# A change to a kernel

A Trainium2 kernel in raw Bass. Each change is traced through the code before it is run; then its result is given, and at the end why.

## The inputs

The reference program's inputs, by name, type and shape:

~~~text
x: float32 [3125, 256]
src: int32 [50000]
dst: int32 [50000]
edge_attr_64: float32 [50000, 64]
edge_weight: float32 [50000]
L0_gnn_W: float32 [512, 256]
L0_gnn_b: float32 [256]
L0_mix_wq: float32 [256, 256]
L0_mix_wk: float32 [256, 256]
L0_mix_wv: float32 [256, 256]
L0_mix_wo: float32 [256, 256]
L0_mix_bo: float32 [256]
L0_mix_ln_k_g: float32 [64]
L0_mix_ln_k_b: float32 [64]
L0_mix_ln_v_g: float32 [64]
L0_mix_ln_v_b: float32 [64]
L0_ffn_router_w: float32 [32, 256]
L0_ffn_router_b: float32 [32]
L0_ffn_W1: float32 [32, 256, 64]
L0_ffn_b1: float32 [32, 64]
L0_ffn_W2: float32 [32, 64, 256]
L0_ffn_b2: float32 [32, 256]
L1_gnn_W1: float32 [256, 256]
L1_gnn_b1: float32 [256]
L1_gnn_W2: float32 [256, 256]
L1_gnn_b2: float32 [256]
L1_gnn_W3: float32 [256, 256]
L1_gnn_b3: float32 [256]
L1_mix_t: float32 [4]
L1_mix_w_qkv: float32 [256, 384]
L1_mix_mem_kv: float32 [2, 4, 32, 4]
L1_mix_w_out: float32 [128, 256]
L1_mix_b_out: float32 [256]
L1_mix_g_out: float32 [256]
L1_mix_g_pre: float32 [256]
L1_ffn_attention_mask: float32 [8, 1, 1, 128]
L1_ffn_wr: float32 [256, 1]
L1_ffn_br: float32 [1]
L1_ffn_w1: float32 [256, 1024]
L1_ffn_b1: float32 [1024]
L1_ffn_w2: float32 [1024, 256]
L1_ffn_b2: float32 [256]
L2_gnn_eps: float32 []
L2_gnn_ee_w1: float32 [64, 256]
L2_gnn_ee_b1: float32 [256]
L2_gnn_ee_w2: float32 [256, 256]
L2_gnn_ee_b2: float32 [256]
L2_gnn_w1: float32 [256, 1024]
L2_gnn_b1: float32 [1024]
L2_gnn_g1: float32 [1024]
L2_gnn_be1: float32 [1024]
L2_gnn_w2: float32 [1024, 1024]
L2_gnn_b2: float32 [1024]
L2_gnn_g2: float32 [1024]
L2_gnn_be2: float32 [1024]
L2_gnn_w3: float32 [1024, 256]
L2_gnn_b3: float32 [256]
L2_gnn_bn_g: float32 [256]
L2_gnn_bn_b: float32 [256]
L2_mix_wq: float32 [256, 256]
L2_mix_bq: float32 [256]
L2_mix_wk: float32 [256, 256]
L2_mix_bk: float32 [256]
L2_mix_wv: float32 [256, 256]
L2_mix_bv: float32 [256]
L2_mix_wo: float32 [256, 256]
L2_mix_bo: float32 [256]
L2_ffn_sW1: float32 [256, 256]
L2_ffn_sb1: float32 [256]
L2_ffn_sW2: float32 [256, 128]
L2_ffn_sb2: float32 [128]
L2_ffn_sW3: float32 [128, 256]
L2_ffn_sb3: float32 [256]
L2_ffn_eW1: float32 [4, 256, 128]
L2_ffn_eb1: float32 [4, 128]
L2_ffn_eW2: float32 [4, 128, 64]
L2_ffn_eb2: float32 [4, 64]
L2_ffn_eW3: float32 [4, 64, 256]
L2_ffn_eb3: float32 [4, 256]
L2_ffn_gW: float32 [256, 4]
L2_ffn_gb: float32 [4]
L3_gnn_W_l: float32 [256, 256]
L3_gnn_b_l: float32 [256]
L3_gnn_W_r: float32 [256, 256]
L3_gnn_gamma: float32 [256]
L3_gnn_beta: float32 [256]
L3_mix_Wq: float32 [256, 256]
L3_mix_Wkv: float32 [512, 256]
L3_mix_Wproj: float32 [256, 256]
L3_mix_bproj: float32 [256]
L3_ffn_gate_w: float32 [256, 16]
L3_ffn_gate_b: float32 [16]
L3_ffn_w1: float32 [16, 256, 512]
L3_ffn_b1: float32 [16, 512]
L3_ffn_w2: float32 [16, 512, 256]
L3_ffn_b2: float32 [16, 256]
L3_ffn_gamma: float32 [256]
L3_ffn_beta: float32 [256]
~~~

## The kernel

This version passes the check below. Parts that the changes do not touch are left out, as marked.

~~~python
from contextlib import ExitStack
import numpy as np
import concourse.bass as bass
from concourse import mybir
F32, BF16, I32, I16 = mybir.dt.float32, mybir.dt.bfloat16, mybir.dt.int32, mybir.dt.int16
ALU = mybir.AluOpType
ACT = mybir.ActivationFunctionType
AX = mybir.AxisListType.X
NODES, D = 3125, 256
T, R = 25, 125
EDGES, CH = 50000, 128
BLK = 8
# ... lines 13 to 21 left out
XCT = 270
TABLES = 4
TABLE_ROWS = NODES + CH + -(NODES + CH) % 128
FIVE = 5
# ... lines 26 to 47 left out
    def sb(self, name, shape, dt=F32):
        return self.stack.enter_context(self.nc.sbuf_tensor(f"{self.name}_{name}", shape, dt))
    def ps(self, name, shape, dt=F32):
        return self.stack.enter_context(self.nc.psum_tensor(f"{self.name}_{name}", shape, dt))
    def sem(self, name):
        self.sems.append(self.nc.alloc_semaphore(f"{self.name}_{name}"))
        return self.sems[-1]
    def block(self):
        return self.stack.enter_context(self.nc.Block())
# ... lines 57 to 92 left out
        first, room, beyond = s.sb("first", [R, 6]), s.sb("room", [R, 5]), s.sb("beyond", [R, 5])
        whole = s.sb("whole", [R, 5], I32)
        most, before, coef = s.sb("most", [R, 1]), s.sb("before", [R, 2]), s.sb("coef", [R, 2, 7])
# ... lines 96 to 118 left out
        block = s.block()
        @block.sync
        def _(sp):
            sp.dma_start(coarse[:], d["coarse"].broadcast_to((CH, NB // FINE))).then_inc(last_in, 16)
            sp.wait_ge(cleared, 1)
            for b in range(TABLES):
                sp.dma_start(k["support_dram"][b].rearrange("(p a) n -> p a n", p=128),
                             k["zero_rows"][:].unsqueeze(1).broadcast_to((CH, TABLE_ROWS // 128, D))).then_inc(k["zeroed"], 16)
            sp.dma_start(k["x_all"], d["x"]).then_inc(k["x_in"], 16)
# ... lines 128 to 233 left out
                dve.tensor_scalar(since[:, n, :], at["steps"], before[:, n:n + 1], None, ALU.is_ge)
                dve.tensor_scalar(tile_since[:, n, :], at["steps"][0:T, :], tile_before[:, n:n + 1], None, ALU.is_ge)
            dve.drain()
            for n in range(2):
                dve.tensor_tensor(since[:, 2 + n, :], since[:, n, :], at["steps"], ALU.mult)
                dve.tensor_tensor(tile_since[:, 2 + n, :], tile_since[:, n, :], at["steps"][0:T, :], ALU.mult)
# ... lines 240 to 323 left out
def edges_and_counts(nc, d, k):
    LOTS = ((0, 6), (6, 6), (12, 5))
    SETS = ((0, 4, 2), (4, 4, 4), (8, 4, 7), (12, 4, 9), (16, 3, 12), (19, 3, 14), (22, 3, 16))
    NL, NS, RING, ROWS, STORED = len(LOTS), len(SETS), 6, 8, 5
# ... lines 328 to 332 left out
    with Stage(nc, "edge") as s:
# ... lines 334 to 349 left out
        S = [s.sb(f"S{b}", [CH, D])[:] for b in range(3)] + [flat_qkv[:, n * D:(n + 1) * D] for n in range(3)] + [k["fold"][:, n, :] for n in range(2)]
# ... lines 351 to 359 left out
            s.sem, ("loaded", "setup", "row_free", "lot_ready", "to_ready", "set_ready",
                    "P_ready", "P_kept", "hid_ready", "hid_kept", "S_ready", "S_kept", "sum_ready", "sum_kept", "ct_ready",
                    "ct_kept"))
# ... lines 363 to 365 left out
        block = s.block()
# ... lines 367 to 428 left out
        def _(dve):
# ... lines 430 to 435 left out
            def lot(t, l):
# ... lines 437 to 552 left out
def rest_of_edges(nc, d, k):
    with Stage(nc, "rest") as s:
# ... lines 555 to 575 left out
        (loaded, setup, fetched, made, P_ready, P_kept, hid_kept, S_ready, S_kept, sum_ready, added, to_ready, hots, ct_ready,
         ct_kept, landed, stored, started, done) = map(
            s.sem, ("loaded", "setup", "fetched", "made", "P_ready", "P_kept", "hid_kept", "S_ready", "S_kept", "sum_ready",
                    "added", "to_ready", "hots", "ct_ready", "ct_kept", "landed", "stored", "started", "done"))
        block = s.block()
# ... lines 581 to 587 left out
        def _(sp):
# ... lines 589 to 593 left out
            def body(i):
# ... lines 595 to 598 left out
                sp.dma_start(hid_sum[:].unsqueeze(1), k["hid_dram"][:, bass.ds(tile, 1), :]).then_inc(fetched, 16)
                sp.dma_start(src_row[:], d["src_row"][:, bass.ds(visit, CH)].broadcast_to((CH, CH))).then_inc(fetched, 16)
# ... lines 601 to 611 left out
                sp.dma_start(k["hid_dram"][:, bass.ds(tile, 1), :], hid_sum[:].unsqueeze(1)).then_inc(stored, 16)
# ... lines 613 to 634 left out
        def _(dve):
# ... lines 636 to 640 left out
            def body(i):
# ... lines 642 to 668 left out
                dve.drain().then_inc(made, 1)
# ... lines 670 to 713 left out
        def _(act):
            act.wait_ge(setup, 1)
            def body(i):
                act.wait_ge(P_ready, 2 * i + 2)
                settle(act, started)
                act.activation(P[:], P_ps[:, 0:CH], ACT.Copy).then_inc(P_kept, 1)
# ... lines 720 to 722 left out
                act.activation(S[:], S_ps[:, 0:D], ACT.Copy).then_inc(S_kept, 1)
            every(act, body)
        @block.tensor
        def _(pe):
            pe.wait_ge(loaded, 112)
            pe.wait_ge(setup, 1)
            def body(i):
                tile = listed(pe, i, 1, 6, T - 1)
                pe.wait_ge(fetched, 256 * i + 256)
                pe.wait_ge(made, i + 1)
                settle(pe, started)
                pe.matmul(P_ps[:, 0:CH], to_dst[:], same[:], start=True, stop=True).then_inc(P_ready, 1)
                pe.matmul(hid_ps[:, 0:D], attr[:], w1[:], start=True, stop=True).then_inc(P_ready, 1)
                pe.wait_ge(P_kept, i + 1)
                settle(pe, started)
                pe.matmul(S_ps[:, 0:D], P[:], k["xn"][:, bass.ds(tile, 1), :].rearrange("p a n -> p (a n)"), start=True,
                          stop=True).then_inc(S_ready, 1)
                pe.wait_ge(hid_kept, i + 1)
                settle(pe, started)
                pe.matmul(sum_ps[:, 0:D + 1], to_dst[:], hidden[:], start=True, stop=True).then_inc(sum_ready, 1)
                pe.wait_ge(hots, i + 1)
                settle(pe, started)
                for l in range(5):
                    to = ct_ps[:, l * R:(l + 1) * R] if l < 4 else ct_ps4[:, 0:R]
                    for x in range(2):
                        counted = pe.matmul(to, place[:, 2 * l + x, :], onehot[:, 2 * l + x, :], start=(x == 0), stop=(x == 1),
# ... lines 749 to 758 stand in the diff
        def _(sp):
            for b in range(FIVE):
                sp.dma_start(first[b], k["ct_dram"][b]).then_inc(first_in, 16)
    return first, first_in
def aggregate(nc, d, k, name, x3, first, first_in, source, factor=None, gcn=None):
    times = 3 if gcn else 1
    A, x, wide = k["A"], k["x"], D + 2
    with Stage(nc, name) as s:
        flat_B = k["B_all"].rearrange("p t n -> p (t n)").bitcast(BF16)
        ct = [flat_B[:, b * T * CH:(b + 1) * T * CH] for b in range(FIVE - 1)] + [s.sb("ct", [CH, T * CH], BF16)[:]]
        rest = [s.sb(f"rest{b}", [R, D]) for b in range(3)]
        acc = [s.ps(f"acc{b}", [CH, 512]) for b in range(FIVE)]
        based, one, rest_one, two, parts, over = map(s.sem, ("based", "one", "rest_one", "two", "parts", "over"))
        acc_ready, acc_free = ([s.sem(f"{n}{a}") for a in range(times)] for n in ("acc_ready", "acc_free"))
        ct_in = [[s.sem(f"ct_in{a}{b}") for b in range(FIVE)] for a in range(times)]
        rows_of = A if gcn else source
        if gcn:
            tail = k["xnT"][:].rearrange("p c n -> p (c n)")[:, 3 * T * CH // 2:]
            w3, mid = (tail[:, n * 2 * D:(n + 1) * 2 * D].rearrange("p (c n) -> p c n", c=2) for n in range(2))
            w1t, w2t = k["fold"], k["w_qkv"][:, :, 0:D]
# ... lines 779 to 785 left out
        block = s.block()
# ... lines 787 to 792 left out
        def _(sp):
# ... lines 794 to 796 left out
            for a in range(times):
                if a:
                    sp.wait_ge(over, a)
                for b in range(FIVE):
                    sp.dma_start(ct[b], k["ct_dram"][FIVE + b]).then_inc(ct_in[a][b], 16)
                count = sp.value_load(k["sizes"][0:1, 3:4], min_val=T // FIVE - 2, max_val=(T + XCT) // FIVE - 2)
                with sp.Fori(0, count) as i:
                    for b in range(FIVE):
                        sp.wait_ge(acc_ready[a], FIVE * i + (FIVE + b + 1))
                        sp.dma_start(ct[b], k["ct_dram"][bass.ds(FIVE * i + (2 * FIVE + b), 1)].rearrange("a p n -> (a p) n")
                                     ).then_inc(ct_in[a][b], 16)
        @block.scalar
        def _(act):
            def second(a, t):
                act.wait_ge(rest_one, T * a + t + 1)
                act.activation(x3[:, t, 1, 0:D], rest[t % 3][:], ACT.Copy).then_inc(two, 1)
            if gcn:
                act.wait_ge(mul, 1)
                for n in range(2):
                    act.activation(mid[:, n, :], w_ps[n][:, 0:D], ACT.Copy).then_inc(kept, 1)
                act.wait_ge(mul, 2)
                for n in range(2):
                    act.activation(gcn[:, n, :], w_ps[n][:, 0:D], ACT.Copy).then_inc(kept, 1)
                act.wait_ge(mul, 3)
                for n, to in enumerate((u1, u2)):
                    act.activation(to, w_ps[n][0:R, 0:D], ACT.Copy).then_inc(kept, 1)
            for a in range(times):
                for t in range(T):
                    if gcn:
                        act.wait_ge(based, T * a + t + 1)
                    act.activation(x3[:, t, 0, 0:D], rows_of[:, t, :], ACT.Copy).then_inc(one, 1)
# ... lines 828 to 831 left out
        def _(dve):
            def base(a, t):
                if gcn:
                    column = (k["dinv"] if a == 0 else dinv2)[:, t:t + 1]
                    dve.tensor_scalar(A[:, t, :], (source if a == 0 else A)[:, t, :], column, None, ALU.mult).then_inc(based, 1)
# ... lines 837 to 840 left out
            def last_part(a, t):
                dve.wait_ge(two, T * a + t + 1)
                dve.tensor_tensor(x3[:, t, 2, 0:D], rest[t % 3][:], x3[:, t, 1, 0:D], ALU.subtract).then_inc(parts, 1)
# ... lines 844 to 896 left out
        def _(pe):
# ... lines 898 to 913 left out
            pe.wait_ge(first_in, 16 * FIVE)
            for a in range(times):
                n = D + 1 if gcn and a < 2 else D
                def products(b, counts, src):
                    for part in range(3):
                        last = pe.matmul(acc[b][:, 0:n], counts[0:R, src * CH:(src + 1) * CH], x3[:, src, part, 0:n],
                                         start=(src == 0 and part == 0), stop=(src == T - 1 and part == 2))
                    return last
                for src in range(T):
                    pe.wait_ge(parts, T * a + src + 1)
# ... lines 924 to 934 left out
def gcn_linear(nc, d, k, name, w):
    A, x, RING = k["A"], k["x"], 3
    with Stage(nc, name) as s:
        xt = [s.sb(f"xt{b}", [128, 2, R]) for b in range(RING)]
        pt = [s.ps(f"pt{b}", [128, 2, 256]) for b in range(RING)]
        out = [s.ps(f"out{b}", [R, 512]) for b in range(RING)]
        scaled, turned, xt_ready, out_ready, out_free = map(s.sem, ("scaled", "turned", "xt_ready", "out_ready", "out_free"))
        block = s.block()
        @block.scalar
        def _(act):
            for t in range(T):
                act.wait_ge(turned, t + 1)
                if t >= RING:
                    act.wait_ge(out_ready, t - RING + 1)
                act.activation(xt[t % RING][:], pt[t % RING][:, :, 0:R], ACT.Copy).then_inc(xt_ready, 1)
        @block.tensor
        def _(pe):
            def turn(t):
                pe.wait_ge(scaled, t + 1)
                if t >= RING:
                    pe.wait_ge(xt_ready, t - RING + 1)
                for c in range(2):
                    last = pe.transpose(pt[t % RING][:, c, 0:R], A[:, t, c * 128:(c + 1) * 128], k["ident"][0:R, 0:R])
                last.then_inc(turned, 1)
# ... lines 959 to 970 left out
        def _(dve):
            def scale(t):
# ... lines 973 to 980 left out
def row_stats(nc, d, k, name, source, kind, width=D):
    with Stage(nc, name) as s:
        stats = s.sb("stats", [R, T, 6])
        mv = s.sb("mv", [R, T, 2])
        rv, root = s.sb("rv", [R, T, 1]), s.sb("root", [R, T, 1])
        squares = [s.sb(f"squares{b}", [R, 1, width]) for b in range(2)]
        var_ready, root_ready = s.sem("var_ready"), s.sem("root_ready")
        block = s.block()
        @block.vector
        def _(dve):
            if kind == "norm":
                def square(t, b):
# ... lines 993 to 1017 left out
        def _(act):
            act.wait_ge(var_ready, 1)
            act.activation(root[:], rv[:], ACT.Sqrt).then_inc(root_ready, 1)
def norm_turn(nc, d, k, name, source, rows_to, rms=False, x_in=None):
    LOT = 5
    LOTS = T // LOT
    with Stage(nc, name) as s:
        stats, mv = s.sb("stats", [R, T, 6]), s.sb("mv", [R, T, 2])
        rv, root = s.sb("rv", [R, T, 2]), s.sb("root", [R, T, 2])
# ... lines 1027 to 1029 left out
        pt = [s.ps(f"pt{b}", [128, 2, 256]) for b in range(4)]
        var_ready, root_ready, scaled, rows_ready, xr_ready, turned, pt_free = map(
            s.sem, ("var_ready", "root_ready", "scaled", "rows_ready", "xr_ready", "turned", "pt_free"))
        block = s.block()
        def lot(i):
            return slice(i * LOT, (i + 1) * LOT)
        @block.vector
        def _(dve):
# ... lines 1038 to 1047 left out
            def scales(i):
# ... lines 1049 to 1052 left out
                    dve.tensor_tensor(rv[:, lot(i), 1:2], root[:, lot(i), 1:2], k["scale"][:, lot(i), :], ALU.mult)
# ... lines 1054 to 1058 left out
                    dve.tensor_tensor(turn_scale[:, lot(i), :], rv[:, lot(i), 0:1], k["scale"][:, lot(i), :], ALU.mult)
# ... lines 1060 to 1064 left out
            def columns(i):
                for t in range(i * LOT, (i + 1) * LOT):
                    dve.wait_ge(turned, t + 1)
                    dve.tensor_copy(k["xnT"][:, :, t * R:(t + 1) * R], pt[t % 4][:, :, 0:R]).then_inc(pt_free, 1)
# ... lines 1069 to 1080 left out
        def _(act):
            for i in range(LOTS):
# ... lines 1083 to 1085 left out
                for t in range(i * LOT, (i + 1) * LOT):
                    act.activation(rows_to[:, t, :], source[:, t, :], ACT.Identity, bias=k["shift"][:, t, :],
                                   scale=k["scale"][:, t, :]).then_inc(rows_ready, 1)
                    if rms:
                        if t >= 4:
                            act.wait_ge(turned, t - 3)
                        act.activation(xr[t % 4][:], source[:, t, :], ACT.Identity, bias=turn_shift[:, t, :],
                                       scale=turn_scale[:, t, :]).then_inc(xr_ready, 1)
# ... lines 1094 to 1103 left out
def row_chain(nc, d, k, name, fetched=None, unit=None, affine=None, turn=None, project=None, out=None):
    LOT, RING, OUTS = 5, 5, 3
    LOTS = T // LOT
    x, xn = k["x"], k["xn"]
# ... lines 1108 to 1112 left out
            gain_s, shift_s = s.sb("gain", [R, D]), s.sb("shift", [R, D])
# ... lines 1114 to 1119 left out
                s.sb(n, [R, T, m]) for n, m in (("stats", 6), ("mv", 2), ("rv", 2), ("root", 2), ("scale", 1), ("shift_n", 1),
                                                ("turn_scale", 1), ("turn_shift", 1)))
# ... lines 1122 to 1130 left out
            s.sem, ("loaded", "unit_rooted", "unit_scaled", "unit_ready", "a_var_ready", "a_rooted", "a_scaled", "a_ready", "based",
                    "x_ready", "var_ready", "rooted", "scaled", "rows_ready", "xr_ready", "turned", "pt_free", "out_ready", "out_free",
                    "stored"))
        total = 16 * (2 * bool(affine) + 2 * bool(project))
        each = 2 if rms else 1
        block = s.block()
        def lot(i):
            return slice(i * LOT, (i + 1) * LOT)
        def tiles_of(i):
            return range(i * LOT, (i + 1) * LOT)
        def steps(*parts):
            for step in range(LOTS + max(lag for lag, _ in parts)):
                for lag, part in parts:
                    if 0 <= step - lag < LOTS:
                        part(step - lag)
# ... lines 1146 to 1245 left out
            def columns(i):
                for t in tiles_of(i):
                    dve.wait_ge(turned, t + 1)
                    dve.tensor_copy(k["xnT"][:, :, t * R:(t + 1) * R], pt[t % RING][:, :, 0:R]).then_inc(pt_free, 1)
# ... lines 1250 to 1301 left out
            def columns(i):
                for t in tiles_of(i):
                    act.wait_ge(turned, t + 1)
                    act.activation(k["xnT"][:, :, t * R:(t + 1) * R], pt[t % RING][:, :, 0:R], ACT.Copy).then_inc(pt_free, 1)
# ... lines 1306 to 1347 left out
def ln_sums(nc, d, k, name, wkv, heads):
    hd, G, LOT, RING = D // heads, 2 * heads, 3, 6
    lots = [(a, min(LOT, T - a)) for a in range(0, T, LOT)]
    FEW = 5
    with Stage(nc, name) as s:
        w, mean = s.sb("w", [128, 2, 2 * D]), s.sb("mean", [128, 2 * G])
        gain, shift = s.sb("gain", [1, 2 * D]), s.sb("shift", [1, 2 * D])
        k_gain, v_gain, mask = s.sb("k_gain", [128, D]), s.sb("v_gain", [128, 2]), s.sb("mask", [128, 128])
        ones, zeros = s.sb("ones", [R, 1]), s.sb("zeros", [128, D], BF16)
        square = [s.sb(f"square{b}", [R, 2 * D]) for b in range(RING)]
        z = [s.sb(f"z{b}", [R, 2 * D]) for b in range(RING)]
        z_sum = s.sb("z_sum", [R, 2 * D])
        sums, var, root, inv = (s.sb(n, [R, T, G]) for n in ("sums", "var", "root", "inv"))
        row, scaled = s.sb("row", [1, 2 * D]), s.sb("scaled", [128, 2, 128])
# ... lines 1362 to 1364 left out
         ranked) = map(s.sem, ("loaded", "setup", "centred", "kv_ready", "squared", "reduced", "var_ready", "root_ready", "z_ready",
                               "added", "summed", "done", "row_ready", "ranked"))
# ... lines 1367 to 1369 left out
        block = s.block()
# ... lines 1371 to 1497 left out
def fold(nc, d, k, name, wo, wq=None):
# ... lines 1499 to 1504 left out
        loaded, one, two, kept = map(s.sem, ("loaded", "one", "two", "kept"))
        block = s.block()
        dest = m1 if wq is not None else k["fold"]
        @block.sync
        def _(sp):
            sp.dma_start(woT[:], wo).then_inc(loaded, 16)
            sp.dma_start(wqs[:], wq if wq is not None else wo).then_inc(loaded, 16)
            sp.wait_ge(loaded, 32)
# ... lines 1513 to 1533 left out
                    dve.tensor_copy(k["fold"][:, i, :], ps2[i][:, 0:D])
def two_sources(nc, d, k, name, weight, bias, rows, finish, factors=None, to=None, mixed=None):
# ... lines 1536 to 1538 left out
        xt = [s.sb(f"xt{b}", [128, 2, R]) for b in range(RING)]
        tmp = [s.sb(f"tmp{b}", [R, D]) for b in range(RING)]
        pt = [s.ps(f"pt{b}", [128, 2, 256]) for b in range(RING)]
# ... lines 1542 to 1548 left out
        loaded, scaled, turned, xt_ready, out_ready, out_free = map(
            s.sem, ("loaded", "scaled", "turned", "xt_ready", "out_ready", "out_free"))
        block = s.block()
        @block.sync
        def _(sp):
            if mixed:
                for to_mix, what in ((woT, mixed[0]), (wqs, mixed[1]), (mix_bias, mixed[2])):
                    sp.dma_start(to_mix[:], what).then_inc(mix_in, 16)
            sp.dma_start(w[:], weight).then_inc(loaded, 16)
            sp.dma_start(bc[:], bias).then_inc(loaded, 16)
        @block.tensor
        def _(pe):
            def turn(t):
                if factors is not None:
                    pe.wait_ge(scaled, t + 1)
                if t >= RING:
                    pe.wait_ge(xt_ready, t - RING + 1)
                for c in range(2):
                    last = pe.transpose(pt[t % RING][:, c, 0:R], rows[:, t, c * 128:(c + 1) * 128], k["ident"][0:R, 0:R])
                last.then_inc(turned, 1)
# ... lines 1569 to 1604 left out
        def _(pool):
            if mixed:
                pool.wait_ge(mix_in, 48)
                for t in range(T):
                    pool.tensor_tensor(k["x"][:, t, :], k["x"][:, t, :], mix_bias[:], ALU.add).then_inc(based, 1)
        @block.scalar
        def _(act):
            for t in range(T):
                act.wait_ge(turned, t + 1)
                if t >= RING:
                    act.wait_ge(out_ready, t - RING + 1)
                act.activation(xt[t % RING][:], pt[t % RING][:, :, 0:R], ACT.Copy).then_inc(xt_ready, 1)
# ... lines 1617 to 1628 left out
                    dve.tensor_copy(k["fold"][:, i, :], mix[i][:, 0:D])
# ... lines 1630 to 1652 left out
def linear_rows(nc, d, k, name, source, weight, nk, prepare, finish, n_out=D, vectors=(), temps=()):
    with Stage(nc, name) as s:
        w = s.sb("w", [128, nk, n_out])
        vec = [s.sb(f"vec{n}", [R, v[1]]) for n, v in enumerate(vectors)]
        tmp = [s.sb(f"tmp{n}", shape) for n, shape in enumerate(temps)]
        xs = [s.sb(f"xs{b}", [R, nk * 128]) for b in range(2)]
        xt = [s.sb(f"xt{b}", [128, nk, R]) for b in range(2)]
        pt = [s.ps(f"pt{b}", [128, 4, 128]) for b in range(2)]
        out = [s.ps(f"out{b}", [R, 512]) for b in range(2)]
        loaded, xs_ready, turned, xt_ready, out_ready, out_free = map(
            s.sem, ("loaded", "xs_ready", "turned", "xt_ready", "out_ready", "out_free"))
        block = s.block()
        in_dram = weight is not k["fold"]
        total = 16 * (len(vectors) + in_dram)
        @block.sync
        def _(sp):
            if in_dram:
                sp.dma_start(w[:], weight).then_inc(loaded, 16)
            for v, t in zip(vectors, vec):
                sp.dma_start(t[:], v[0]).then_inc(loaded, 16)
            sp.wait_ge(loaded, total)
        wt = w if in_dram else weight
        @block.scalar
        def _(act):
            act.wait_ge(loaded, total)
            def body(t, b):
                act.wait_ge(turned, t + 3)
                act.wait_ge(out_ready, t + 1)
                act.activation(xt[b][:], pt[b][:, 0:nk, 0:R], ACT.Copy).then_inc(xt_ready, 1)
            tiles(act, body)
# ... lines 1683 to 1687 left out
            def turn(t, b):
                pe.wait_ge(xs_ready, t + 1)
                pe.wait_ge(xt_ready, t + 1)
                for c in range(nk):
                    last = pe.transpose(pt[b][:, c, 0:R], xs[b][:, c * 128:(c + 1) * 128], k["ident"][0:R, 0:R])
                last.then_inc(turned, 1)
# ... lines 1694 to 1714 left out
def copy_in(source):
    def prepare(dve, t, xs, vec, tmp):
        dve.tensor_copy(xs[:].rearrange("p (a n) -> p a n", a=1), source[:, bass.ds(t, 1), :])
    return prepare
def whole_rows(nc, d, k, name, steps, vectors=()):
    with Stage(nc, name) as s:
        vec = [s.sb(f"vec{n}", [R, v[1]]) for n, v in enumerate(vectors)]
        loaded = s.sem("loaded")
        block = s.block()
        @block.sync
        def _(sp):
            for v, t in zip(vectors, vec):
                sp.dma_start(t[:], v[0]).then_inc(loaded, 16)
        @block.vector
        def _(dve):
            dve.wait_ge(loaded, 16 * len(vectors))
            steps(dve, vec)
def project(nc, d, k, name, weight, n_out, into, bias=None, add=False):
# ... lines 1733 to 1737 left out
        loaded, out_ready, out_free = map(s.sem, ("loaded", "out_ready", "out_free"))
        block = s.block()
        total = 16 * (1 + (bias is not None))
        @block.sync
        def _(sp):
            sp.dma_start(w[:], weight).then_inc(loaded, 16)
            if bias is not None:
                sp.dma_start(bc[:], bias).then_inc(loaded, 16)
            sp.wait_ge(loaded, total)
# ... lines 1747 to 1787 left out
        loaded, to_exp, exped = s.sem("loaded"), s.sem("to_exp"), s.sem("exped")
        block = s.block()
        soft = kind == "soft_two"
        @block.sync
        def _(sp):
            sp.dma_start(down[:].rearrange("p a n -> p (a n)"), d["down"][:, 32 - E:32]).then_inc(loaded, 16)
            sp.wait_ge(loaded, 16)
# ... lines 1795 to 1844 left out
def rank_gate(nc, d, k, name, keep):
    SHIFTS = (25, 18, 11, 4, 0)
# ... lines 1847 to 1850 left out
        steps, first = s.sb("steps", [128, len(SHIFTS) + 1], I32), s.sb("first", [128, 1])
# ... lines 1852 to 2183 left out
        def _(sp):
            sp.dma_start(bias[:], b1).then_inc(loaded, 16)
            for e in range(E):
                if e >= 2:
                    sp.wait_ge(w_free, e - 1)
                sp.dma_start(W1[e % 2][:], w1[e:e + 1].rearrange("a p c n -> (a p) c n")).then_inc(w_in[e % 2], 16)
                sp.dma_start(W2[e % 2][:], w2[e:e + 1].rearrange("a p c n -> (a p) c n")).then_inc(w_in[e % 2], 16)
                sp.dma_start(B2[e % 2][:], b2[e:e + 1, :].broadcast_to((128, D))).then_inc(w_in[e % 2], 16)
# ... lines 2192 to 2213 left out
            def turn(g):
                pe.wait_ge(xr_ready, g + 1)
                for c in range(2):
                    last = pe.transpose(pt[:, c, 0:128], xr[:, c * 128:(c + 1) * 128], k["ident"][:])
                last.then_inc(turned, 1)
# ... lines 2219 to 2293 left out
        def _(sp):
            sp.dma_start(bias[:], b1).then_inc(loaded, 16)
            for g in range(N):
                if g >= WB:
                    sp.wait_ge(out_ready, g - WB + 1)
                e = sp.value_load(k["block_expert"][0:1, g:g + 1], min_val=0, max_val=E - 1)
                sp.dma_start(W1[g % WB][:], w1[bass.ds(e, 1)].rearrange("a p c n -> (a p) c n")).then_inc(w_in[g % WB], 16)
                sp.dma_start(W2[g % WB][:], w2[bass.ds(e, 1)].rearrange("a p c n -> (a p) c n")).then_inc(w_in[g % WB], 16)
        @block.gpsimd
        def _(pool):
            def rows_in(g):
                if g >= XB:
                    pool.wait_ge(turned, g - XB + 1)
                pool.indirect_dma_start(xr[g % XB][:], None, k["xn_dram"],
                                        bass.IndirectOffsetOnAxis(ap=k["fetch_at"][:, g:g + 1], axis=0)).then_inc(x_in[g % XB], 16)
            for g in range(N):
                rows_in(g)
        @block.tensor
        def _(pe):
            def turn(g):
                pe.wait_ge(x_in[g % XB], 16 * (g // XB) + 16)
                if g >= 2:
                    pe.wait_ge(xT_ready, g - 1)
                for c in range(2):
                    last = pe.transpose(pt[g % 2][:, c, :], xr[g % XB][:, c * 128:(c + 1) * 128], k["ident"][:])
                last.then_inc(turned, 1)
# ... lines 2320 to 2419 left out
        def _(sp):
            for to, src in ((w, d["w_qkv"]), (g_pre, d["g_pre"]), (w_out, d["w_out"]), (mask, d["mask32"]),
                            (mem_k, d["mem_k"]), (mem_v, d["mem_v"])):
                sp.dma_start(to[:], src).then_inc(loaded, 16)
            sp.wait_ge(loaded, 96)
        @block.gpsimd
        def _(pool):
            def fetch(t, b):
                pool.wait_ge(kv_ready, t + 1)
                pool.tensor_copy(xt[b][:], k["xnT"][:, :, rows(t)]).then_inc(xt_ready, 1)
            tiles(pool, fetch)
# ... lines 2431 to 2465 left out
        def _(act):
            act.wait_ge(low_ready, 1)
            act.activation(mem_e[:], mem_k[:], ACT.Exp, bias=low[:]).then_inc(mem_ready, 1)
            def body(t, b):
                act.wait_ge(kv_ready, t + 1)
                settle(act, started)
                act.activation(ke[b][:], keys[:, rows(t)], ACT.Exp, bias=low[:]).then_inc(ke_ready, 1)
            tiles(act, body)
# ... lines 2474 to 2513 left out
        def _(dve):
            dve_steps(dve, ts, to_act, to_dve)
        @block.scalar
        def _(act):
            act_steps(act, ts, to_act, to_dve)
# ... lines 2519 to 2597 left out
            def turn(t, layer):
                pe.wait_ge(zn_ready[layer], t + 1)
                for c in range(8):
                    last = pe.transpose(t_ps[:, c, 0:R], zn[layer][:, c * 128:(c + 1) * 128], k["ident"][0:R, 0:R])
                    if c % 4 == 3:
                        last.then_inc(zt_ready[layer], 1)
# ... lines 2604 to 2647 left out
            def columns(t):
                act.wait_ge(summed, t + 1)
                act.activation(xt[t % 2][:], pt[:, 0:2, 0:R], ACT.Copy).then_inc(xt_ready, 1)
# ... lines 2651 to 2737 left out
        def _(sp):
            for to, name in ((sw1, "s_w1"), (sw2, "s_w2"), (sw3, "s_w3"), (ew1, "e_w1"), (ew2, "e_w2"), (ew3, "e_w3"),
                             (sb1, "s_b1"), (sb2, "s_b2"), (eb1, "e_b1"), (eb2, "e_b2"), (sb3, "sb3")):
                sp.dma_start(to[:], d[name]).then_inc(loaded, 16)
            sp.wait_ge(loaded, 176)
# ... lines 2743 to 2813 left out
def mix_and_aggregate(nc, d, k, name, wkv, bkv, wq, bq, wo, bo, greatest, factor):
    STATIC, SLOT = 4 * FIVE, 14
    A, x, xn, xnT = k["A"], k["x"], k["xn"], k["xnT"]
    with Stage(nc, name) as s:
# ... lines 2818 to 2828 left out
        norm, inv = s.sb("norm", [R, 8, 1]), s.sb("inv", [R, 8, 1])
        xt = [qkv[:, b * 2 * R:(b + 1) * 2 * R].rearrange("p (c n) -> p c n", c=2) for b in range(2)]
# ... lines 2831 to 2833 left out
        pt, out = acc[2][:].rearrange("p (c n) -> p c n", c=2), acc[3:5]
# ... lines 2835 to 2840 left out
        first_in = [s.sem(f"first_in{g}") for g in range(5)]
# ... lines 2842 to 2849 left out
        def _(sp):
            sp.dma_start(w[:], wkv).then_inc(w_in, 16)
            sp.dma_start(bias[:], bkv if bkv is not None else d["zero_row"]).then_inc(w_in, 16)
            for g in range(5):
                part = slice(g * 5 * CH, (g + 1) * 5 * CH)
# ... lines 2855 to 2868 left out
        def _(pe):
            def products(to, counts, src):
                for part in range(3):
                    last = pe.matmul(to[:, 0:D], counts[0:R, src * CH:(src + 1) * CH], x3[:, src, part, :],
                                     start=(src == 0 and part == 0), stop=(src == T - 1 and part == 2))
                return last
# ... lines 2875 to 2892 left out
            def turn(u):
                pe.wait_ge(qs_ready, u + 1)
                if u:
                    pe.wait_ge(xt_ready, u)
                for c in range(2):
                    last = pe.transpose(pt[:, c, 0:R], z[u % 3][:, D + c * 128:D + (c + 1) * 128], k["ident"][0:R, 0:R])
                last.then_inc(turned, 1)
# ... lines 2900 to 2998 left out
        def _(dve):
            def split_rest(t):
                dve.wait_ge(one, t + 1)
                dve.tensor_tensor(rest[t % 3], xn[:, t, :], x3[:, t, 0, :], ALU.subtract).then_inc(rest_one, 1)
            def split_last(t):
                dve.wait_ge(two, t + 1)
                dve.tensor_tensor(x3[:, t, 2, :], rest[t % 3], x3[:, t, 1, :], ALU.subtract).then_inc(parts, 1)
            def lower(t):
                dve.wait_ge(kv_ready, t + 1)
                if t >= 3:
                    dve.wait_ge(summed, t - 2)
                    dve.wait_ge(added, t - 2)
                dve.tensor_tensor(z[t % 3][:], kv_ps[t % 2][:], bias[:], ALU.add).then_inc(kv_kept, 1)
                dve.drain()
                if t >= 2:
                    dve.wait_ge(exp_ready, t - 1)
                dve.tensor_scalar(low[t % 2], z[t % 3][:, 0:D], 0.0, None, ALU.min).then_inc(low_ready, 1)
            def upper(t):
                dve.wait_ge(exp_ready, t + 1)
                dve.scalar_tensor_tensor(z[t % 3][:, 0:D], z[t % 3][:, 0:D], 0.0, exps[t % 2], ALU.max, ALU.add).then_inc(z_ready, 1)
            def by_heads(array):
                return array.rearrange("p (h n) -> p h n", n=32)
            def elu(u):
                zq, qs = z[u % 3][:, 0:D], z[u % 3][:, D:2 * D]
                dve.wait_ge(q_ready, u + 1)
# ... lines 3024 to 3041 left out
                dve.tensor_tensor(by_heads(qs), by_heads(zq), inv[:].broadcast_to((R, 8, 32)), ALU.mult).then_inc(qs_ready, 1)
            def add(t, bank):
                dve.wait_ge(acc_ready, t + 1)
                if factor is None:
                    dve.tensor_copy(A[:, t, :], acc[bank][0:R, 0:D]).then_inc(acc_free, 1)
                else:
                    dve.scalar_tensor_tensor(A[:, t, :], xn[:, t, :], factor, acc[bank][0:R, 0:D], ALU.mult, ALU.add).then_inc(acc_free, 1)
# ... lines 3049 to 3098 left out
def scaled_steps(nc, d, k, name, source, func, steps, vectors=()):
    with Stage(nc, name) as s:
        vec = [s.sb(f"vec{n}", [R, v[1]]) for n, v in enumerate(vectors)]
        loaded, scaled, started = s.sem("loaded"), s.sem("scaled"), s.sem("started")
        block = s.block()
        @block.sync
        def _(sp):
            for v, t in zip(vectors, vec):
                sp.dma_start(t[:], v[0]).then_inc(loaded, 16)
            if vectors:
                sp.wait_ge(loaded, 16 * len(vectors))
        @block.scalar
        def _(act):
            with act.Fori(0, T) as t:
                act.activation(source[:, bass.ds(t, 1), :].rearrange("p a n -> p (a n)"),
                               source[:, bass.ds(t, 1), :].rearrange("p a n -> p (a n)"), func,
                               bias=col(k["shift"], t), scale=col(k["scale"], t)).then_inc(scaled, 1)
        @block.vector
        def _(dve):
            if vectors:
                dve.wait_ge(loaded, 16 * len(vectors))
            with dve.Fori(0, T // 5) as i:
                dve.wait_ge(scaled, 5 * i + 5)
                to = lambda array: array[:, bass.ds(5 * i, 5), :]
                steps(dve, to(source), to, vec)
                dve.drain()
def col(array, t):
    return array[:, bass.ds(t, 1), :].rearrange("p a n -> p (a n)")
def layer0(nc, d, k):
    x, xn, A = k["x"], k["xn"], k["A"]
    with Stage(nc, "edges") as s:
# ... lines 3130 to 3136 left out
        norm_turn(nc, d, k, "l0n", x, xn, x_in=(k["x_in"], 16))
# ... lines 3138 to 3142 left out
    two_sources(nc, d, k, "l0g", d["g0_w"], d["g0_b"], A, relu_add, mixed=(d["m0_wo"], d["m0_wq"], d["m0_bo"]))
    gates = k["gates"][:, 0:T * 32].rearrange("p (t e) -> p t e", e=32)
    row_chain(nc, d, k, "l0u", turn="plain", project=(d["r0_w"], 32, gates, d["r0_b"]))
    gate(nc, d, k, "l0h", 32, "first")
    expert_places(nc, d, k, "l0p", 32, [k["hots"][0][:].rearrange("p (t e) -> p t e", e=32)])
    block_experts(nc, d, k, "l0e", 32, 64, 1, d["f0_w1"], d["f0_b1"], d["f0_w2"])
def layer1(nc, d, k):
    x, xn, A, B = k["x"], k["xn"], k["A"], k["B"]
    def dve_steps(dve, ts, to_act, to_dve):
        dve.tensor_scalar(k["deg1"][:], k["deg"][:], 1.0, None, ALU.add)
        dve.tensor_scalar(ts[0][:], k["deg"][:], 1.0, None, ALU.max)
        dve.drain().then_inc(to_act, 1)
        dve.reciprocal(k["rdeg"][:], ts[0][:])
        dve.wait_ge(to_dve, 1)
        dve.reciprocal(k["dinv"][:], ts[1][:])
    def act_steps(act, ts, to_act, to_dve):
        act.wait_ge(to_act, 1)
        act.activation(ts[1][:], k["deg1"][:], ACT.Sqrt).then_inc(to_dve, 1)
    batch(nc, "l1d", [[R, T]] * 2, dve_steps, act_steps)
    def relu_to_x(dve, t):
# ... lines 3163 to 3201 stand in the diff
    gates = k["gates"][:, 0:T].rearrange("p (t e) -> p t e", e=1)
    row_chain(nc, d, k, "l1u", turn="plain", project=(d["f1_wr"], 1, gates, d["f1_br"]))
    rank_gate(nc, d, k, "l1i", NODES // 2 - 1)
    def gated_bias(dve, vec):
        dve.tensor_tensor(x[:], x[:], xn[:], ALU.add)
        dve.drain()
        for t in range(T):
            dve.scalar_tensor_tensor(x[:, t, :], vec[0][:], k["gates"][:, 2 * t:2 * t + 1], x[:, t, :], ALU.mult, ALU.add)
    whole_rows(nc, d, k, "l1b", gated_bias, vectors=[(d["f1_b2"], D)])
    experts(nc, d, k, "l1e", 2, 128, 4, ACT.Gelu_apprx_tanh, d["f1_w1"], d["f1_b1"], d["f1_w2"], x)
def layer2(nc, d, k):
    x, xn, A, B = k["x"], k["xn"], k["A"], k["B"]
    norm_turn(nc, d, k, "l2n", x, xn)
    with Stage(nc, "eps") as s:
# ... lines 3216 to 3218 left out
        def _(sp):
            sp.dma_start(raw[:], d["eps"]).then_inc(ready, 16)
        @block.vector
        def _(dve):
            dve.wait_ge(ready, 16)
            dve.tensor_scalar(k["eps2"][:], raw[:], 2.0, None, ALU.add)
# ... lines 3225 to 3227 left out
    row_chain(nc, d, k, "l2u", affine=(B, d["bn_g"], d["bn_b"], True), turn="plain", project=(d["gW"], 4, gates, d["gb"]))
    gate(nc, d, k, "l2i", 4, "soft_two")
    small_experts(nc, d, k, x)
def layer3(nc, d, k, out):
    x, xn, A, B = k["x"], k["xn"], k["A"], k["B"]
    norm_turn(nc, d, k, "l3n", x, xn)
    mix_and_aggregate(nc, d, k, "l3a", d["m3_wkv"], None, d["m3_wq"], None, d["m3_wo"], d["m3_bo"], True, None)
    squares = k["scale"][:].rearrange("p t n -> p (t n)")
    def squared(dve, t, row):
        dve.scalar_tensor_tensor(k["hots"][0][:, 0:D], row, 1.0, row, ALU.mult, ALU.mult, accum_out=squares[:, t:t + 1])
    two_sources(nc, d, k, "l3g", d["g3_w"], d["g3_b"], A, squared, factors=k["rdeg"], to=B)
    gates = k["gates"][:, 0:T * 16].rearrange("p (t e) -> p t e", e=16)
    row_chain(nc, d, k, "l3w", unit=(B, squares), affine=(B, d["g3_gamma"], d["g3_beta"], False), turn="plain",
              project=(d["f3_gw"], 16, gates, d["f3_gb"]))
# ... lines 3242 to 3244 left out
    def gated_sum(dve, t):
        dve.scalar_tensor_tensor(A[:, t, :], A[:, t, :], k["slot_gate"][0][:, t:t + 1], xn[:, t, :], ALU.mult, ALU.add)
        dve.drain()
        dve.scalar_tensor_tensor(A[:, t, :], B[:, t, :], k["slot_gate"][1][:, t:t + 1], A[:, t, :], ALU.mult, ALU.add)
    row_chain(nc, d, k, "l3y", fetched=([A, B], gated_sum), affine=(A, d["f3_gamma"], d["f3_beta"], False), out=out)
def program(nc, d, out):
    with Stage(nc, "all") as s:
# ... lines 3252 to 3277 left out
        k["ct_dram"] = nc.dram_tensor("counts", (T + XCT, CH, T * CH), BF16, kind="Internal").ap()
# ... lines 3279 to 3285 left out
def lay_out(i):
# ... lines 3287 to 3291 left out
    def columns(v, p=128):
        return np.asarray(v).reshape(-1, p).T
# ... lines 3294 to 3298 left out
    def plan_columns():
        p = np.arange(R)
        tiles = p[:, None] == 5 * np.arange(T)
        steps, visit = np.repeat([[1, 1, 1, 1, 1, 0, 0]], R, axis=0), np.repeat([[1, 0, 0, 0, 0, 0, 0]], R, axis=0)
        parts = {
# ... lines 3304 to 3415 left out
~~~

## The check

Each version is built for the chip and then run in the instruction-level simulator with its race detector on. The run must end, and the outputs must be finite and agree with the reference within bounds. A version can fail by a data race, a semaphore race, a deadlock, NaN or inf, wrong values, a read of memory that it has not written, or a refusal by the build. The simulator fills memory that was never written with NaN and refuses most reads of bytes that still belong to an earlier tile.

## Change 1, to the kernel above

~~~diff
--- before.py
+++ after.py
@@ -749,10 +749,150 @@
                                             skip_group_check=True)
                 counted.then_inc(ct_ready, 1)
             every(pe, body)
-def load_first(nc, d, k, outer):
+def mixer_rows(nc, d, k, name, bias, gain, first, first_in):
+    C, LOT = 128, 5
+    LOTS = T // LOT
+    x, xn, B = k["x"], k["xn"], k["B"]
+    flat_q = k["A"][:].rearrange("p t n -> p (t n)")[:, 0:T * C]
+    with Stage(nc, name) as s:
+        bias_s, gain_s = s.sb("bias", [R, D]), s.sb("gain", [R, D])
+        most, total = (s.sb(n, [R, T * 4, 1]) for n in ("most", "total"))
+        xt = [s.sb(f"xt{b}", [C, R]) for b in range(2)]
+        stats, mv, square, mean_square, root, scale = (
+            s.sb(n, [R, T, m]) for n, m in (("stats", 6), ("mv", 2), ("square", 1), ("mean_square", 1), ("root", 1), ("scale", 1)))
+        q_ps = [s.ps(f"q_ps{b}", [R, 8, C]) for b in range(2)]
+        pt, out = [s.ps(f"pt{b}", [C, 512]) for b in range(2)], [s.ps(f"out{b}", [R, 512]) for b in range(2)]
+        (loaded, q_ready, lowered, exp_ready, soft_ready, turned, xt_ready, out_ready, out_free, squares_ready, rooted, scaled, normed,
+         summed) = map(s.sem, ("loaded", "q_ready", "lowered", "exp_ready", "soft_ready", "turned", "xt_ready", "out_ready", "out_free",
+                               "squares_ready", "rooted", "scaled", "normed", "summed"))
+        block = s.block()
+        def lot(i):
+            return slice(i * LOT, (i + 1) * LOT)
+        def tiles_of(i):
+            return range(i * LOT, (i + 1) * LOT)
+        def heads(i):
+            return slice(i * LOT * 4, (i + 1) * LOT * 4)
+        def q_heads(i):
+            return flat_q[:, i * LOT * C:(i + 1) * LOT * C].rearrange("p (g n) -> p g n", n=32)
+        def steps(*parts):
+            for step in range(LOTS + max(lag for lag, _ in parts)):
+                for lag, part in parts:
+                    if 0 <= step - lag < LOTS:
+                        part(step - lag)
+        @block.sync
+        def _(sp):
+            sp.dma_start(bias_s[:], bias).then_inc(loaded, 16)
+            sp.dma_start(gain_s[:], gain).then_inc(loaded, 16)
+            sp.wait_ge(q_ready, LOTS)
+            for b in range(FIVE):
+                sp.dma_start(first[b], k["ct_dram"][b]).then_inc(first_in, 16)
+        @block.gpsimd
+        def _(pool):
+            for t in range(T):
+                pool.tensor_tensor(x[:, t, :], x[:, t, :], xn[:, t, :], ALU.add).then_inc(summed, 1)
+        @block.tensor
+        def _(pe):
+            def queries(i):
+                if i >= 2:
+                    pe.wait_ge(lowered, i - 1)
+                for j, t in enumerate(tiles_of(i)):
+                    for c in range(2):
+                        last = pe.matmul(q_ps[i % 2][:, j, :], k["xnT"][:, c, t * R:(t + 1) * R], k["w_qkv"][:, c, 0:C],
+                                         start=(c == 0), stop=(c == 1))
+                last.then_inc(q_ready, 1)
+            def turn(t):
+                pe.wait_ge(soft_ready, t // LOT + 1)
+                if t >= 2:
+                    pe.wait_ge(xt_ready, t - 1)
+                pe.transpose(pt[t % 2][:, 0:R], flat_q[:, t * C:(t + 1) * C], k["ident"][0:R, 0:R]).then_inc(turned, 1)
+            def product(t):
+                pe.wait_ge(xt_ready, t + 1)
+                if t >= 2:
+                    pe.wait_ge(out_free, t - 1)
+                pe.matmul(out[t % 2][:, 0:D], xt[t % 2][:], k["fold"][:, 0, :], start=True, stop=True).then_inc(out_ready, 1)
+            queries(0)
+            queries(1)
+            for i in range(LOTS):
+                if i + 2 < LOTS:
+                    queries(i + 2)
+                turn(i * LOT)
+                for t in tiles_of(i):
+                    if t + 1 < (i + 1) * LOT:
+                        turn(t + 1)
+                    product(t)
+        @block.scalar
+        def _(act):
+            def exps(i):
+                act.wait_ge(lowered, i + 1)
+                act.activation(q_heads(i), q_heads(i), ACT.Exp).then_inc(exp_ready, 1)
+            def columns(i):
+                for t in tiles_of(i):
+                    act.wait_ge(turned, t + 1)
+                    if t >= 2:
+                        act.wait_ge(out_ready, t - 1)
+                    act.activation(xt[t % 2][:], pt[t % 2][:, 0:R], ACT.Copy).then_inc(xt_ready, 1)
+            def roots(i):
+                act.wait_ge(squares_ready, i + 1)
+                act.activation(root[:, lot(i), :], mean_square[:, lot(i), :], ACT.Sqrt).then_inc(rooted, 1)
+            def over_norm(i):
+                act.wait_ge(scaled, i + 1)
+                for t in tiles_of(i):
+                    last = act.activation(B[:, t, :], B[:, t, :], ACT.Copy, scale=scale[:, t, :])
+                last.then_inc(normed, 1)
+            steps((0, exps), (3, over_norm), (1, columns), (2, roots))
+        @block.vector
+        def _(dve):
+            def lowers(i):
+                dve.wait_ge(q_ready, i + 1)
+                made = q_ps[i % 2][:, 0:LOT, :].rearrange("p a (h n) -> p (a h) n", n=32)
+                dve.tensor_reduce(most[:, heads(i), :], made, AX, ALU.max)
+                dve.drain()
+                dve.tensor_tensor(q_heads(i), made, most[:, heads(i), :].broadcast_to((R, LOT * 4, 32)),
+                                  ALU.subtract).then_inc(lowered, 1)
+            def softs(i):
+                dve.wait_ge(exp_ready, i + 1)
+                dve.tensor_reduce(total[:, heads(i), :], q_heads(i), AX, ALU.add)
+                dve.drain()
+                dve.reciprocal(total[:, heads(i), :], total[:, heads(i), :])
+                dve.drain()
+                dve.tensor_tensor(q_heads(i), q_heads(i), total[:, heads(i), :].broadcast_to((R, LOT * 4, 32)),
+                                  ALU.mult).then_inc(soft_ready, 1)
+            def products(i):
+                for t in tiles_of(i):
+                    dve.wait_ge(out_ready, t + 1)
+                    dve.tensor_tensor(B[:, t, :], out[t % 2][:, 0:D], bias_s[:], ALU.add).then_inc(out_free, 1)
+                dve.drain()
+                for t in tiles_of(i):
+                    dve.bn_stats(stats[:, t, :], B[:, t, :])
+                dve.drain()
+                for t in tiles_of(i):
+                    dve.bn_aggr(mv[:, t, :], stats[:, t, :])
+                dve.drain()
+                dve.tensor_tensor(square[:, lot(i), :], mv[:, lot(i), 0:1], mv[:, lot(i), 0:1], ALU.mult)
+                dve.drain()
+                dve.tensor_tensor(square[:, lot(i), :], square[:, lot(i), :], mv[:, lot(i), 1:2], ALU.add)
+                dve.drain()
+                dve.tensor_scalar(mean_square[:, lot(i), :], square[:, lot(i), :], float(D), None, ALU.mult).then_inc(squares_ready, 1)
+            def scales(i):
+                dve.wait_ge(rooted, i + 1)
+                dve.tensor_scalar(square[:, lot(i), :], root[:, lot(i), :], 1e-12, None, ALU.max)
+                dve.drain()
+                dve.reciprocal(scale[:, lot(i), :], square[:, lot(i), :]).then_inc(scaled, 1)
+            def to_x(i):
+                dve.wait_ge(normed, i + 1)
+                dve.scalar_tensor_tensor(B[:, lot(i), :], B[:, lot(i), :], float(D) ** 0.5,
+                                         gain_s[:].unsqueeze(1).broadcast_to((R, LOT, D)), ALU.mult, ALU.mult)
+                dve.drain()
+                dve.wait_ge(summed, LOT * (i + 1))
+                dve.tensor_tensor(x[:, lot(i), :], x[:, lot(i), :], B[:, lot(i), :], ALU.add)
+            dve.wait_ge(loaded, 32)
+            steps((0, lowers), (3, scales), (1, softs), (2, products), (3, to_x))
+def first_counts(k, outer):
     spare = k["xnT"][:].rearrange("p c n -> p (c n)").bitcast(BF16)
     first = [spare[:, b * T * CH:(b + 1) * T * CH] for b in range(3)] + [outer.sb(f"first{b}", [CH, T * CH], BF16)[:] for b in range(2)]
-    first_in = outer.sem("first_in")
+    return first, outer.sem("first_in")
+def load_first(nc, d, k, outer):
+    first, first_in = first_counts(k, outer)
     with Stage(nc, "early") as s:
         block = s.block()
         @block.sync
@@ -3163,39 +3303,9 @@
         dve.scalar_tensor_tensor(x[:, t, :], A[:, t, :], 0.0, x[:, t, :], ALU.max, ALU.add)
     row_chain(nc, d, k, "l1n", fetched=([A], relu_to_x), turn="rms")
     softmax_keys(nc, d, k, "l1k")
-    q = A[:].rearrange("p t n -> p (t n)")[:, 0:T * 128].rearrange("p (t n) -> p t n", n=128)
-    heads = A[:].rearrange("p t n -> p (t n)")[:, 0:T * 128].rearrange("p (g n) -> p g n", n=32)
-    project(nc, d, k, "l1q", k["w_qkv"][:, :, 0:128], 128, q)
-    def q_dve(dve, ts, to_act, to_dve):
-        most, total = ts
-        dve.tensor_reduce(most[:], heads, AX, ALU.max)
-        dve.drain()
-        dve.tensor_tensor(heads, heads, most[:].broadcast_to((R, T * 4, 32)), ALU.subtract)
-        dve.drain().then_inc(to_act, 1)
-        dve.wait_ge(to_dve, 1)
-        dve.tensor_reduce(most[:], heads, AX, ALU.add)
-        dve.drain()
-        dve.reciprocal(total[:], most[:])
-        dve.drain()
-        dve.tensor_tensor(heads, heads, total[:].broadcast_to((R, T * 4, 32)), ALU.mult)
-    def q_act(act, ts, to_act, to_dve):
-        act.wait_ge(to_act, 1)
-        act.activation(q, q, ACT.Exp).then_inc(to_dve, 1)
     with Stage(nc, "gcn") as s:
-        first, first_in = load_first(nc, d, k, s)
-        batch(nc, "l1x", [[R, T * 4, 1]] * 2, q_dve, q_act)
-        def to_b(dve, t, out, vec, tmp):
-            dve.tensor_tensor(B[:, bass.ds(t, 1), :], out, vec[0][:].unsqueeze(1), ALU.add)
-        linear_rows(nc, d, k, "l1o", q, k["fold"], 1, copy_in(q), to_b, vectors=[(d["m1_b"], D)])
-        row_stats(nc, d, k, "l1p", B, "norm")
-        def rms_add(dve, part, to, vec):
-            dve.scalar_tensor_tensor(part, part, float(D) ** 0.5, vec[0][:].unsqueeze(1).broadcast_to((R, 5, D)),
-                                     ALU.mult, ALU.mult)
-            dve.drain()
-            dve.tensor_tensor(part, part, to(xn), ALU.add)
-            dve.drain()
-            dve.tensor_tensor(to(x), to(x), part, ALU.add)
-        scaled_steps(nc, d, k, "l1y", B, ACT.Identity, rms_add, vectors=[(d["m1_g"], D)])
+        first, first_in = first_counts(k, s)
+        mixer_rows(nc, d, k, "l1x", d["m1_b"], d["m1_g"], first, first_in)
         x3, w = s.sb("x3", [R, T, 3, D + 2], BF16), s.sb("w", [128, 2, D])
         aggregate(nc, d, k, "l1a", x3, first, first_in, xn, gcn=w)
         gcn_linear(nc, d, k, "l1w", w)
~~~

### Trace

1. The diff, hunk by hunk.
 - Hunk 1 adds `mixer_rows`. It has SBUF tensors `bias`, `gain`, `most`, `total`, `xt` x2 and statistics, PSUM `q_ps` x2, `pt` x2, `out` x2, fourteen semaphores, and programs for all five engines over A, B, x, xn, xnT, `w_qkv` and `fold`.
 - Hunk 1 also splits `load_first` into `first_counts` (buffers and `first_in`) and the load itself.
 - Hunk 2 removes from layer1 the query projection, `q_dve`/`q_act`, `linear_rows` "l1o", `row_stats` and `scaled_steps`. It calls `first_counts` and `mixer_rows` instead.

2. PSUM footprint. `q_ps` is [R, 8, C] fp32, 8*128*4 = 4096 bytes, two banks each, so four. `pt` and `out` are 2048 bytes each, four more. That is eight banks, exactly the chip's number. Does a matmul cross a bank? Tile j covers bytes 512j to 512j+512; j = 0..3 sit in the first bank and j = 4 in the second. Each group finishes c=0 and c=1 before the next start, so a later `start` clears no open group. Any PSUM held by the enclosing program is in unprinted lines.

3. `first_counts` and the early load. `first[0..2]` are views of xnT, which `queries` reads. Could the DMA overwrite xnT too soon? `sp.wait_ge(q_ready, LOTS)` wants 5, and `last.then_inc(q_ready, 1)` sits on the last matmul of each lot. The Trainium skill's tensor-engine page states that MATMULs complete in program order, so 5 means every read of xnT has ended. `first_in` belongs to the outer stage and `aggregate` waits for 80 on it, which the five DMAs of 16 supply.

4. Query ring. `queries(2)` reuses `q_ps[0]` after `pe.wait_ge(lowered, 1)`, and `lowered` is raised by the second reader in `lowers(0)`, which follows a drain. `queries(4)` waits for 3, that is `lowers(2)`. The ring holds.

5. Softmax in A. `lowers(0)` writes A columns 0:640, `exps(0)` waits for `lowered` 1, `softs(0)` for `exp_ready` 1, and `turn(0)` for `soft_ready` 1. Each in-place step has its drain or semaphore. The operands have one PSUM input at most, in `lowers` and in `products`.

6. Now the engine orders, since each queue runs its waits in program order. The `steps` helper runs, for each step, the parts in listed order.
 - DVE: step 0 `lowers(0)`. Step 1 `lowers(1)`, `softs(0)`. Step 2 `lowers(2)`, `softs(1)`, `products(0)`. Step 3 `lowers(3)`, `scales(0)`, `softs(2)`, `products(1)`, `to_x(0)`.
 - ACT: step 0 `exps(0)`. Step 1 `exps(1)`, `columns(0)`. Step 2 `exps(2)`, `columns(1)`, `roots(0)`. Step 3 `exps(3)`, `over_norm(0)`, `columns(2)`, `roots(1)`.
 - PE: `queries(0)`, `queries(1)`, `queries(2)`, turn 0, turn 1, product 0, turn 2, product 1, turn 3, product 2, turn 4, products 3 and 4; then `queries(3)`, turn 5, turn 6, product 5, turn 7, product 6, turn 8, product 7, turn 9, product 8, product 9.

7. First lot, does it get through? Product 2 waits for `out_free` 1, from `products(0)` on DVE step 2. Before it stand `lowers(2)`, needing `q_ready` 3 (`queries(2)` is issued before turn 0), and `softs(1)`, needing `exp_ready` 2 (ACT `exps(1)` precedes `columns(0)`). Both are met, so products 0..4 drain, `out_free` reaches 5 and `squares_ready` reaches 1.

8. Second lot. `queries(3)` needs `lowered` 2, met. Turn 5 needs `soft_ready` 2, met by `softs(1)`. Product 5 needs `out_free` 4 and product 6 needs 5, both met by lot 0. Product 7 runs `pe.wait_ge(out_free, t - 1)` with 6. That sixth increment is t = 5 in `products(1)`, on DVE step 3.

 What must DVE pass before it? `lowers(3)` needs `q_ready` 4, met. Then `scales(0)` runs `dve.wait_ge(rooted, i + 1)`, 1. `rooted` is raised only in `roots`, and `roots(0)` is on ACT step 2 after `columns(1)`.

9. Can `columns(1)` finish first? It covers t = 5..9. For t = 8 it needs `turned` 9 and `out_ready` 7: turn 8 and product 6 stand before product 7, so it passes. For t = 9 it runs `act.wait_ge(turned, t + 1)` with 10, and `act.wait_ge(out_ready, t - 1)` with 8. Turn 9 is issued on PE after product 7, and `out_ready` 8 is product 7 itself.

 So product 7 waits for DVE `products(1)`, which stands behind `scales(0)`, which waits for ACT `roots(0)`, which stands behind `columns(1)`, which waits for turn 9 and product 7. The cycle closes.

10. Could any other increment break it? `out_free` is raised only in `products`, `rooted` only in `roots`, `turned` only in `turn`. All start at the stage's fresh values. The skill's PSUM page states strict FIFO for the scalar and vector queues, and PE's reordering is limited to weight loads, so no engine jumps past its wait. The two `out` banks give just two products of slack, while the lot needs five.

11. Remaining places, briefly. `summed` is raised per tile by GpSimd on SBUF operands and `to_x(i)` waits for 5(i+1), consistent. `over_norm` waits for `scaled` and its scale is a [R, 1] operand. The mean square as mean² + variance, times D, gives the sum of squares, and its root is scaled by sqrt(D): the RMS form is sound. None of these is reached past lot 0.

12. Weighing. Memory ordering, banks and arithmetic hold as far as printed. The lag order puts `roots(0)` after `columns(1)` on ACT and `scales(0)` before `products(1)` on DVE, and with two output banks this stops on every schedule at product 7. The forecast is a deadlock.

Verdict before the run: it deadlocks (chance of passing: 3 in 100).

### Result

The version deadlocked.

~~~text
DeadlockException: Deadlock detected!
simulate(): machine quiescent with 10 timeline(s) still parked — deadlock:
  Core 0: PE waits for DVE, DVE waits for ACT, ACT waits for PE.
  The program has branches, so an instruction said to be still to come may never run.
  Core 0: PE is stuck at I-23537 (Matmult, kernel.py:812): l1x_out_free (Sem109) is 5 and must be >= 6. DVE I-23843 (TensorTensor, kernel.py:863) would add 1, but comes 8 instructions after I-23833, where DVE is stuck; 19 more instructions would add to it.
  Core 0: DVE is stuck at I-23833 (TensorScalarPtr, kernel.py:878): l1x_rooted (Sem111) is 0 and must be >= 1. ACT I-23685 (Activation, kernel.py:836) would add 1, but comes 3 instructions after I-23682, where ACT is stuck; 4 more instructions would add to it.
  Core 0: ACT is stuck at I-23682 (EventSemaphore, just before kernel.py:833): l1x_turned (Sem106) is 9 and must be >= 10. PE I-23540 (Matmult, kernel.py:807) would add 1, but comes 2 instructions after I-23537, where PE is stuck; 15 more instructions would add to it.
  Core 0: PL is stuck at I-24025 (EventSemaphore, just before kernel.py:46): barrier_Pool_Activation_PE_DVE_SP_gather (Sem96) is 0 and must be >= 4. PE I-24018 (Drain, just after kernel.py:812) would add 1, but comes 78 instructions after I-23537, where PE is stuck; 179 more instructions would add to it.
  Core 0: SP is stuck at I-23415 (DMACopy, kernel.py:788): l1x_q_ready (Sem102) is 4 and must be >= 5. PE I-23557 (Matmult
~~~

## Trying a fix

Step 9 found it: PE waits for out_free 6 (at 5), DVE for rooted 1 (at 0), ACT for turned 10 (at 9). ACT's order (1, columns), (2, roots) sets it off. The next lot's columns must follow roots; moving roots also keeps DVE's order.

~~~diff
--- before.py
+++ after.py
@@ -840,5 +840,5 @@
                     last = act.activation(B[:, t, :], B[:, t, :], ACT.Copy, scale=scale[:, t, :])
                 last.then_inc(normed, 1)
-            steps((0, exps), (3, over_norm), (1, columns), (2, roots))
+            steps((0, exps), (3, over_norm), (2, roots), (1, columns))
         @block.vector
         def _(dve):
~~~

On step 2, roots(0) needs only products(0), which columns(0) feeds from step 1. scales(0) then passes, products(1) raises out_free to 6, and columns(1) completes. Later steps, the final lags included, repeat this without a cycle; over_norm(i) finds rooted i+1 already raised. No count or space changes. What remains is code that the deadlocked run did not reach, among it the Copy with a tensor scale, the single normed increment per lot, and the aggregation behind the stage. Chance of passing: 88 in 100.

The patched version passed the check.

The run confirms that `roots` ahead of `columns` cures the deadlock; it was not run on a chip. No wait is added and the five-engine overlap stays. "The next lot's columns must follow roots" is false as a necessity: by the code, DVE's `(3, scales)` after `(2, products)`, with `to_x` last, also opens the circle. No run tested that order.

## Why change 1 failed

The rule is that an in-order engine cannot pass a wait at the head of its queue. It comes from the code's wait order, together with the strict FIFO that the Trainium skill gives for ACT and DVE and the in-order MATMULs on PE. A chip would hang too.

Before the change, `linear_rows`, `row_stats` and `scaled_steps` were separate stages, and `row_stats` took one root over all tiles after the stage of the products, so no root stood on ACT between two lots of the copies that feed the products.

The trace in hindsight. Steps 6 to 9 decided it: they listed each engine's order and followed the circle to its close.

Step 10 is loose in "the lot needs five": the lot does have five products, but for `columns(1)` to finish, three products of lot 1 are needed, 5, 6 and 7; two are free to run and the third is the blocked one.

Step 11 is false in "None of these is reached past lot 0": the GpSimd loop has no wait, and PL is parked at the closing barrier, so its 25 additions were passed.

The deadlock left the RMS arithmetic untested; the patched version's pass bears step 11 out on it, within the check's bounds. Step 2 left the enclosing program's PSUM to unprinted lines; the simulated run shows the build got through.

To carry over. When a software pipeline is spread over several in-order engines, list each engine's parts within one step and check that no part needed to free a small ring stands behind a part that cannot finish until that same freeing has happened. Here `roots` stood behind `columns`, and two `out` banks do not carry PE through a lot of five; the patched version puts `roots` first.
